# A change to a kernel

A Trainium2 kernel in Tile. Each change is traced through the code before it is run; then its result is given, and at the end why.

## The inputs

From the reference program:

~~~python
kernel_name = 'mk_seq_preln_d1_jaxref_r4_332231'
_drawn_inputs = setup_inputs
def setup_inputs(seed: int=0):
    np.random.seed(seed)
    _w = jnp.asarray
    def _L0_attn_setup():
        import jax, jax.numpy as jnp
        import numpy as np
        B, S, QD = (2, 1024, 512)
        H, D = (32, 64)
        INNER = H * D
        key = jax.random.key(seed)
        ks = jax.random.split(key, 6)
        scale = 1.0 / np.sqrt(QD)
        return {'hidden_states': jax.random.normal(ks[0], (B, S, QD), dtype=jnp.float32), 'Wq': jax.random.normal(ks[1], (QD, INNER), dtype=jnp.float32) * scale, 'Wk': jax.random.normal(ks[2], (QD, INNER), dtype=jnp.float32) * scale, 'Wv': jax.random.normal(ks[3], (QD, INNER), dtype=jnp.float32) * scale, 'Wo': jax.random.normal(ks[4], (INNER, QD), dtype=jnp.float32) * (1.0 / np.sqrt(INNER)), 'bo': jax.random.normal(ks[5], (QD,), dtype=jnp.float32) * 0.01}
    _L0_attn_in = _L0_attn_setup()
    def _L0_ffn_setup():
        import jax, jax.numpy as jnp
        import numpy as np
        E, TOP_K, D, H = (8, 2, 512, 352)
        B, S = (2, 512)
        key = jax.random.key(seed)
        ks = jax.random.split(key, 8)
        x = jax.random.normal(ks[0], (B, S, D), dtype=jnp.float32)
        gate_w = jax.random.normal(ks[1], (E, D), dtype=jnp.float32) * (1.0 / np.sqrt(D))
        gate_b = jax.random.normal(ks[2], (E,), dtype=jnp.float32) * 0.01
        bias = jnp.zeros((E,), dtype=jnp.float32)
        w1 = jax.random.normal(ks[3], (E, H, D), dtype=jnp.float32) * (1.0 / np.sqrt(D))
        b1 = jax.random.normal(ks[4], (E, H), dtype=jnp.float32) * 0.01
        w2 = jax.random.normal(ks[5], (E, D, H), dtype=jnp.float32) * (1.0 / np.sqrt(H))
        b2 = jax.random.normal(ks[6], (E, D), dtype=jnp.float32) * 0.01
        return {'x': x, 'gate_w': gate_w, 'gate_b': gate_b, 'bias': bias, 'w1': w1, 'b1': b1, 'w2': w2, 'b2': b2}
    _L0_ffn_in = _L0_ffn_setup()
    _d = {'L0_attn_hidden_states': _L0_attn_in['hidden_states'], 'L0_attn_Wq': _L0_attn_in['Wq'], 'L0_attn_Wk': _L0_attn_in['Wk'], 'L0_attn_Wv': _L0_attn_in['Wv'], 'L0_attn_Wo': _L0_attn_in['Wo'], 'L0_attn_bo': _L0_attn_in['bo'], 'L0_ffn_gate_w': _L0_ffn_in['gate_w'], 'L0_ffn_gate_b': _L0_ffn_in['gate_b'], 'L0_ffn_bias': _L0_ffn_in['bias'], 'L0_ffn_w1': _L0_ffn_in['w1'], 'L0_ffn_b1': _L0_ffn_in['b1'], 'L0_ffn_w2': _L0_ffn_in['w2'], 'L0_ffn_b2': _L0_ffn_in['b2']}
    _x0 = _d['L0_attn_hidden_states']
    _d['L0_attn_hidden_states'] = jax.random.normal(jax.random.fold_in(jax.random.key(seed), 1), (1, 2048, 512), dtype=_x0.dtype)
    del _x0
    return _d
def setup_inputs(seed=0):
    import zlib
    import numpy as np
    out = dict(_drawn_inputs(seed))
    spreads = {'L0_ffn_bias': (0.0, 0.1)}
    factors = {'L0_ffn_b1': 8.0, 'L0_ffn_b2': 8.0}
    for name, (base, spread) in spreads.items():
        noise = np.random.default_rng([zlib.crc32(name.encode()), seed]).standard_normal(out[name].shape)
        drawn = base * np.exp(spread * noise) if base else spread * noise
        out[name] = jnp.asarray(drawn.astype(out[name].dtype))
    for name, factor in factors.items():
        out[name] = (out[name] * factor).astype(out[name].dtype)
    return out
~~~

## The kernel

This version passes the check below. Parts that the changes do not touch are left out, as marked.

~~~python
from contextlib import ExitStack
from itertools import chain, repeat
import concourse.bass as bass
import concourse.tile as tile
from concourse import mybir
from concourse.bass import ds, ts
from concourse.masks import make_identity
from concourse._compat import with_exitstack
FP = mybir.dt.float32
FR = mybir.dt.float32r
BF = mybir.dt.bfloat16
I32 = mybir.dt.int32
U32 = mybir.dt.uint32
AF = mybir.ActivationFunctionType
ALU = mybir.AluOpType
AX = mybir.AxisListType
# ... lines 17 to 23 stand in the diff
    tc: tile.TileContext,
    x: bass.AP,
    wq: bass.AP,
    wk: bass.AP,
    wv: bass.AP,
    wo: bass.AP,
    bo: bass.AP,
    gate_w: bass.AP,
    gate_b: bass.AP,
    bias: bass.AP,
    w1: bass.AP,
    b1: bass.AP,
    w2: bass.AP,
    b2: bass.AP,
    out: bass.AP,
):
    nc = tc.nc
    S, C = x.shape
    INNER = wq.shape[1]
    E, HF = b1.shape
    D = 64
    CC = C // P
    NT = S // P
# ... lines 47 to 52 left out
    NH = -(-HF // P)
    HL = HF - (NH - 1) * P
    NTT = 2 * NT + E - 1
    J = NT
    EPS = 1e-5
    F1B = 2
    WARM = 10
    G1 = 9
    F1 = -(-(2 * G1 * P - E * (P - 1)) // P) // 2 * 2
    assert E * J == P and E * NT == P
# ... lines 63 to 68 stand in the diff
    const = ctx.enter_context(tc.tile_pool(name="const", bufs=1))
    fp1 = ctx.enter_context(tc.tile_pool(name="fp1", bufs=1))
    dram = ctx.enter_context(tc.tile_pool(name="dram", bufs=1, space=DRAM))
    ps = ctx.enter_context(tc.tile_pool(name="ps", bufs=2, space=PSUM))
    KB = 256
    W1N = E * CC * HF
    W2N = E * NH * C
    AREA = 2 * W1N + W2N
    area = const.tile([P, AREA], FR, name="area")
    def region(kb, n):
        return area[:, kb * KB : kb * KB + n]
    xT = [
        region(k0, 16 * KB).rearrange("p (l c s) -> p l c s", l=2, c=CC) for k0 in (0, 16, 32, 88)
    ]
    slot_s = [
        region(k0, 16 * KB).rearrange("p (c l n) -> p c l n", c=CC, l=2) for k0 in (48, 104)
    ]
    slot_n = [
        region(k0, 16 * KB).rearrange("p (c l n) -> p c l n", c=CC, l=2) for k0 in (64, 120)
    ]
    kvt = region(80, 4 * KB).rearrange("p (l a b) -> p l a b", l=2, a=PP)
    stage = region(84, 4 * KB).rearrange("p (l n) -> p l n", l=2)
    wos = [region(k0, 4 * KB).rearrange("p (l n) -> p l n", l=2) for k0 in (80, 84)]
    w1a = [
        area[:, l * W1N : (l + 1) * W1N].rearrange("p (e c h) -> p e c h", e=E, c=CC)
        for l in range(2)
    ]
    w1f = [area[:, l * W1N : (l + 1) * W1N] for l in range(2)]
    w2h = area[:, 2 * W1N :].rearrange("p (e k n) -> p e k n", e=E, k=NH)
    xnd = dram.tile([NT, P, 2, C], FR, name="xnd")
# ... lines 99 to 106 stand in the diff
        return ps.tile([P, 512], FP, tag="acc", bufs=4, name=name)
    def mm_bank(name):
        return ps.tile([P, 512], FP, tag="mm", bufs=2, name=name)
    def aux_bank(name):
        return ps.tile([P, 512], FP, tag="aux", bufs=2, name=name)
    def mm3(o, lhs, rhs, start, stop):
        (lh, ll), (rh, rl) = lhs, rhs
        first = nc.tensor.matmul(o, lh, rh, start=start, stop=False)
        nc.tensor.matmul(o, lh, rl, start=False, stop=False)
        nc.tensor.matmul(o, ll, rh, start=False, stop=stop)
        return first
    def split(hi, lo, src, on=nc.vector):
        return nc.scalar.copy(hi, src), on.tensor_sub(lo, src, hi.bitcast(FP))
    def hold(held, behind):
        after = mybir.DependencyInfo(mybir.DependencyClass.Sync, mybir.DependencyReason.SCHED_ONLY)
        for ins in held:
            tc.add_manual_dep(ins.ins, behind.ins.name, after, reason="order")
    def words(engine, o, i):
        engine.dma_start(o.bitcast(FP), i.bitcast(FP))
    ident = const.tile([P, P], FP, name="ident")
    make_identity(nc, ident)
# ... lines 128 to 136 stand in the diff
    rows = ExitStack()
    rawp = rows.enter_context(rawp)
    attn = ExitStack()
    fpb = attn.enter_context(tc.tile_pool(name="fpb", bufs=1))
    frw = attn.enter_context(tc.tile_pool(name="frw", bufs=1))
    xs = {}
    def load_x(t):
        xs[t] = fpb.tile([P, C], FP, tag="x", bufs=3, name="xt")
# ... lines 145 to 151 stand in the diff
    load_x(0)
    for c in range(CC):
        raw_load(("k", 0, c), wk[ts(c, P), ts(0, QW)])
    load_x(1)
    def norm(xt, dst):
        sm = const.tile([P, 16], FP, tag="sm", bufs=3, name="sm")
        st, mv, sd, rs = sm[:, 0:6], sm[:, 6:8], sm[:, 8:9], sm[:, 9:10]
        first = nc.vector.bn_stats(st, xt)
# ... lines 160 to 162 left out
        last = nc.vector.tensor_scalar(dst, xt, mv[:, 0:1], rs, ALU.subtract, ALU.mult)
        return first, root, last
    def norm_sums(xt, more):
        sm = const.tile([P, 16], FP, tag="sm", bufs=3, name="sm")
        total, nm = (sm[:, n : n + 1] for n in range(2))
        nc.vector.scalar_tensor_tensor(xt, more, 1.0, xt, ALU.mult, ALU.add, accum_out=total)
        nc.vector.tensor_scalar_mul(nm, total, -1.0 / C)
        return sm
    def norm_end(xt, sm, dst):
        nm, ss, sd, rs, nr = (sm[:, n : n + 1] for n in range(1, 6))
        nc.scalar.activation(dst, xt, AF.Square, bias=nm, accum_out=ss)
        nc.scalar.activation(sd, ss, AF.Sqrt, bias=eps, scale=1.0 / C)
        nc.vector.reciprocal(rs, sd)
        nc.vector.tensor_mul(nr, nm, rs)
        nc.scalar.activation(dst, xt, AF.Identity, bias=nr, scale=rs)
    def transpose4(src, name):
        tp = aux_bank(name)
        tp3 = tp.rearrange("p (c s) -> p c s", c=4)
        for c in range(4):
            nc.tensor.transpose(tp3[:, c, :], src[:, ts(c, P)], ident)
        return tp3
    xns, gacc, kts, kacc = {}, {}, {}, {}
    def a_norm(t):
        xn = fpb.tile([P, C], FP, tag="xn", bufs=3, name="xn")
        ins = norm(xs.pop(t), xn)
        tp3 = transpose4(xn, "xtp")
        b, tt = divmod(t, TT)
        ins += split(xT[b][:, 0, :, ts(tt, P)], xT[b][:, 1, :, ts(tt, P)], tp3)
        xns[t] = frw.tile([P, 2, C], FR, tag="xs", bufs=3, name="xn_hl")
        ins += split(xns[t][:, 0, :], xns[t][:, 1, :], xn)
        words(nc.sync, xnd[t], xns[t])
        return ins
    def a_xn(s):
        xns[s] = frw.tile([P, 2, C], FR, tag="xs", bufs=3, name="xn_hl")
        words(nc.sync, xns[s], xnd[s % NT])
    def xt_parts(t, c):
        b, tt = divmod(t, TT)
        return xT[b][:, 0, c, ts(tt, P)], xT[b][:, 1, c, ts(tt, P)]
    def parts(slot, c):
        return slot[:, c, 0, :], slot[:, c, 1, :]
    def a_k(s):
        j, t = divmod(s, NT)
        pk = mm_bank("pk")
        for c in range(CC):
            mm3(pk, xt_parts(t, c), parts(slot_s[j % 2], c), c == 0, c == CC - 1)
        k = frp.tile([P, 2, QW], FR, tag="kk", bufs=2, name="k")
# ... lines 209 to 216 left out
        else:
            nc.vector.scalar_tensor_tensor(kacc[j], pk, 0.0, kacc[j], ALU.max, ALU.add)
        return relu
    def a_g(s):
        j, t = divmod(s, NT)
        if t == 0:
            gacc[j] = [acc_bank(f"g{c}") for c in range(CC)]
        k, xn = kts.pop(s), xns.pop(s)
        for c in range(CC):
            mm3(
                gacc[j][c], (xn[:, 0, ts(c, P)], xn[:, 1, ts(c, P)]), (k[:, 0, :], k[:, 1, :]),
                t == 0, t == NT - 1,
            )
        if t == NT - 1:
            for c in range(CC):
                split(slot_n[1][:, c, 0, :], slot_n[1][:, c, 1, :], gacc[j][c])
    ksb = {}
    def a_kv(j):
        for p0 in range(0, PP, 2):
            pkv = aux_bank("pkv").rearrange("p (a l b) -> p a l b", a=2, l=2)
            for p in range(p0, p0 + 2):
                for c in range(CC):
                    w, g = slot_n[0][:, c], slot_n[1][:, c]
                    nc.tensor.matmul(
                        pkv[:, p - p0], w[:, 0, ts(p, P)], g[:, :, ts(p, P)],
                        start=c == 0, stop=False,
                    )
                    nc.tensor.matmul(
                        pkv[:, p - p0, 0, :], w[:, 1, ts(p, P)], g[:, 0, ts(p, P)],
                        start=False, stop=c == CC - 1,
                    )
            for r in range(0, P, D):
                o = slice(r, r + D)
                kv = fpb.tile([P, 2, D], FP, tag="kvs", bufs=1, name="kvs")[o]
                nc.scalar.copy(kv, pkv[o, :, 1, o])
# ... lines 252 to 255 left out
        ka = frw.tile([P, 2, QW], FR, tag="xs", bufs=3, name="ka")
# ... lines 257 to 260 left out
        nc.scalar.copy(ksb[j], pks)
    qs, qTs, x1s, xn2s, x2Ts, ms, pos, pgs = {}, {}, {}, {}, {}, {}, {}, {}
    def b_x1(s):
        j, t = divmod(s, NT)
        x1s[s] = fpb.tile([P, C], FP, tag="x1", bufs=4, name="x1")
        if j == 0:
            load = nc.sync.dma_start(x1s[s], x[ts(t, P), :])
# ... lines 268 to 272 left out
    def b_q(s):
        j, t = divmod(s, NT)
        pq = mm_bank("pq")
        for c in range(CC):
            mm3(pq, xt_parts(t, c), parts(slot_s[j % 2], c), c == 0, c == CC - 1)
# ... lines 278 to 280 left out
    def b_n(s):
# ... lines 282 to 286 left out
        n = rc.tile([P, HQ, 1], FP, tag="n", bufs=2, name="n")
        nc.vector.tensor_reduce(n, qk.rearrange("p (h d) -> p h d", h=HQ), AX.X, ALU.add)
# ... lines 289 to 291 left out
        nc.vector.tensor_tensor(
            qn.rearrange("p (h d) -> p h d", h=HQ), q3, n.to_broadcast([P, HQ, D]), ALU.mult
        )
        qs[s] = qn
    def b_t(s):
        tp3 = transpose4(qs.pop(s), "qtp")
        qT = frw.tile([P, 2, PP, P], FR, tag="xs", bufs=3, name="qT")
# ... lines 299 to 303 left out
    def b_m(j, p):
        if p == 0:
            ms[j] = frp.tile([P, 2, PP, P], FR, tag="kk", bufs=2, name="kv_sb")
# ... lines 307 to 312 left out
    def b_o(s):
        j, t = divmod(s, NT)
        po = acc_bank("po")
        qT = qTs.pop(s)
        for p in range(PP):
            mm3(po, (qT[:, 0, p, :], qT[:, 1, p, :]), parts(slot_n[j % 2], p), p == 0, p == PP - 1)
        pos[s] = po
    def b_add(s):
        j, t = divmod(s, NT)
        x1 = x1s.pop(s)
        nc.vector.tensor_add(x1, x1, pos.pop(s))
        yield
        nc.sync.dma_start(x1d[t], x1)
# ... lines 326 to 336 stand in the diff
        x2T = frp.tile([P, CC, P], FP, tag="kk", bufs=2, name="x2T")
        nc.scalar.copy(x2T, tp3)
        x2Ts[t] = x2T
    route = {}
    scattered, loaded = {}, {}
    def apart(ins, others):
        for other in others:
            tc.declare_no_dep(ins.ins, other.ins, reason="other rows")
    def b_g(t):
        x2T = x2Ts.pop(t)
        pg = acc_bank("pg")
        for c in range(CC):
            nc.tensor.matmul(pg[:, 0:E], x2T[:, c, :], gw[:, c, :], start=c == 0, stop=c == CC - 1)
        pgs[t] = pg
    def b_s(t):
        pg = pgs.pop(t)
        sc = rc.tile([P, E], FP, tag="sc", bufs=2, name="sc")
        nc.vector.tensor_add(sc, pg[:, 0:E], gsum)
        top = rc.tile([P, 8], FP, tag="top", bufs=2, name="top")
        nc.vector.max(top, sc)
        at = rc.tile([P, 8], U32, tag="at", bufs=2, name="at")
        nc.vector.max_index(at, top, sc)
        ef = rc.tile([P, 2, 1], FP, tag="ef", bufs=3, name="ef")
        nc.vector.tensor_copy(ef[:, :, 0], at[:, 0:2])
        mk = rc.tile([P, 2, E], BF, tag="mk", bufs=3, name="mk")
        nc.vector.tensor_tensor(
# ... lines 363 to 369 stand in the diff
        pr = acc_bank("pr")
        nc.tensor.matmul(pr[:, 0:E], upper, m_all[:, t], start=True, stop=False)
        nc.tensor.matmul(pr[:, 0:E], ones_bf, macc, start=False, stop=True)
        nc.vector.tensor_add(macc, macc, m_all[:, t])
        mr = rc.tile([P, 2, E], FP, tag="mr", bufs=2, name="mr")
        nc.vector.tensor_tensor(
            mr, mk, pr[:, 0:E].rearrange("p (a e) -> p a e", a=1).to_broadcast([P, 2, E]), ALU.mult
        )
        rk = rc.tile([P, 2, 1], FP, tag="rk", bufs=2, name="rk")
        nc.vector.tensor_reduce(rk, mr, AX.X, ALU.add)
        nc.vector.scalar_tensor_tensor(
            place[:, t, :], ef[:, :, 0], float(SB * P), rk[:, :, 0], ALU.mult, ALU.add
        )
        xn2 = xn2s.pop(t)
        for n in range(2):
            ins = nc.gpsimd.indirect_dma_start(
                xs_d[:, :], at_place(t, n), xn2, None
            )
            apart(ins, scattered.values())
            apart(ins, loaded.values())
            scattered[t, n] = ins
    def at_place(t, n):
        return bass.IndirectOffsetOnAxis(place[:, t, n : n + 1].bitcast(U32), 0)
    def b_zero():
        pz = acc_bank("pz")
        nc.tensor.matmul(pz[0:1, 0:E], ones_bf[:, 0:1], macc, start=True, stop=True)
        nc.vector.tensor_add(behind, pz[0:1, 0:E], ends)
    def b_zeros(experts):
        for e in experts:
            at = nc.values_load(
                behind[0:1, e : e + 1], engines=[mybir.EngineType.SP], min_val=0,
                max_val=(NB - 1) * P,
                skip_runtime_bounds_check_because="an expert has no more rows than there are tokens",
            )
            ins = nc.sync.dma_start(xs_d[ds(at, P), :], xs_b[NB])
# ... lines 405 to 416 stand in the diff
        nc.tensor.matmul(pw, idle[:, 0:P], idle, start=True, stop=True)
    wk0 = [
        raw_split(
            ("k", 0, c), slot_s[0][:, c, 0, :], slot_s[0][:, c, 1, :],
            nc.gpsimd if c >= 2 else nc.vector,
        )
        for c in range(CC)
# ... lines 424 to 426 left out
    hold([hi for hi, lo in wk0], n0[1])
    hold([lo for hi, lo in wk0[:2]], n0[2])
# ... lines 429 to 433 left out
    def a_step(s):
        j, t = divmod(s, NT)
        if j == 0:
            if t + 2 < NT:
                load_x(t + 2)
            if t + 1 < NT:
                ins = a_norm(t + 1)
                hold([ins[0]], normed[t][2 if t else 4])
                normed[t + 1] = ins
        if s + 1 >= NT and s + 1 < NQ * NT:
            a_xn(s + 1)
        if t == 8 and j + 1 < NQ:
            for c in range(CC):
                hold([raw_load(("k", j + 1, c), wk[ts(c, P), ts(j + 1, QW)])], k_done[s - 1])
# ... lines 448 to 453 left out
        if t == 9 and j == NQ - 1:
            for c in range(CC):
                raw_load(("q", 0, c), wq[ts(c, P), ts(0, QW)])
# ... lines 457 to 459 left out
        if t == 12:
            for c in range(CC):
                raw_load(("v", j, c), wv[ts(c, P), ts(j, QW)])
# ... lines 463 to 469 left out
        if 0 <= w < n_w1:
            if w == 0:
                hold([raw_load(("w1", 0), w1[:, ts(0, 512)])], k_done[s - 1])
            raw_split(("w1", w), stage[:, 0, :], stage[:, 1, :])
            for l in range(2):
                words(nc.sync, w1d[l][:, ts(w, 512)], stage[:, l, :])
            if w + 1 < n_w1:
                hold([raw_load(("w1", w + 1), w1[:, ts(w + 1, 512)])], k_done[s - 1])
# ... lines 478 to 484 left out
    class Late:
        def __getattr__(self, name):
            def start(*args, **kw):
                ins = getattr(nc.gpsimd, name)(*args, **kw)
                hold([ins], k_done[NC - 1])
                return ins
            return start
    pool = Late()
    ones_bf = rc.tile([P, P], BF, name="ones_bf")
    pool.memset(ones_bf, 1.0)
    ones = frw.tile([P, P], FR, name="ones")
    pool.tensor_copy(ones, ones_bf)
    upper = rc.tile([P, P], BF, name="upper")
    pool.affine_select(
        out=upper, in_=ones_bf, compare_op=ALU.is_gt, fill=0.0, base=0, pattern=[[1, P]],
# ... lines 500 to 513 stand in the diff
    nc.vector.tensor_scalar_mul(ends, iota[0:1, 0:E], float(SB * P))
    behind = rc.tile([1, E], I32, name="behind")
    e_of = rc.tile([P, 1], FP, name="e_of")
    nc.vector.tensor_scalar(e_of, part, 1.0 / E, -(E - 1) / (2.0 * E), ALU.mult, ALU.add)
    nc.vector.tensor_scalar(e_of, e_of, 12582912.0, 12582912.0, ALU.add, ALU.subtract)
    nc.vector.scalar_tensor_tensor(e_of, e_of, -float(E), part, ALU.mult, ALU.add)
    e_sb = rc.tile([P, 1], FP, name="e_sb")
    nc.vector.tensor_scalar_mul(e_sb, e_of, float(SB))
    e_bf = rc.tile([P, 1], BF, name="e_bf")
    nc.vector.tensor_copy(e_bf, e_of)
    tables = frp.tile([P, 3, P], BF, tag="hT", bufs=2, name="tables")
    same, upto, before = (tables[:, n] for n in range(3))
    nc.vector.tensor_scalar(
        same.rearrange("p (t e) -> p t e", e=E), iota8.to_broadcast([P, NT, E]), e_of, None,
        ALU.is_equal,
# ... lines 529 to 534 left out
    m01 = const.tile([P, 2], FP, name="m01")
    nc.vector.tensor_scalar(m01[:, 0:1], part, E - 0.5, None, ALU.is_lt)
    nc.vector.tensor_scalar(m01[:, 1:2], part, E - 0.5, None, ALU.is_gt)
    spare = rc.tile([1, NTT], BF, name="spare")
    nc.vector.tensor_scalar(
        spare, iota[0:1, 0:NTT], -float(2 * NT), 0.0, ALU.add, ALU.max
    )
    nc.vector.tensor_scalar_add(spare, spare, float(NB))
    macc = rc.tile([P, E], BF, name="macc")
    nc.vector.memset(macc, 0.0)
# ... lines 545 to 558 stand in the diff
    gsum = const.tile([P, E], FP, name="gsum")
    pool.tensor_add(gsum, gb[:, 0, :], gb[:, 1, :])
    gw = rc.tile([P, CC, E], FP, name="gw")
    pool.dma_start(gw, gate_w.rearrange("(c p) e -> p c e", p=P))
    bo_b = fpb.tile([P, C], FP, name="bo_b")
    pool.dma_start(bo_b, bo.partition_broadcast(P))
    b1m = const.tile([P, HF], FR, name="b1m")
    b1r = temp()[:, 0:HF]
    pool.memset(b1r, 0.0)
    for n in range(2):
        pool.dma_start(b1r[n * E : (n + 1) * E, :], b1)
    b1h = temp()[:, 0:HF]
# ... lines 571 to 573 left out
    pool.tensor_scalar(b1h, b1h, m01[:, 0:1], None, ALU.mult)
    pool.tensor_scalar(b1r, b1r, m01[:, 1:2], None, ALU.mult)
    pool.tensor_add(b1m, b1h, b1r)
    pool.memset(area[:, 80 * KB : 84 * KB].bitcast(FP), 0.0)
# ... lines 578 to 582 left out
    def load_o(j, p):
        raw_load(("o", j, p), wo[j * QW + p * P : j * QW + (p + 1) * P, :])
    def load_w1(l, e):
        n = CC * HF
        words(nc.gpsimd, w1f[l][:, e * n : (e + 1) * n], w1d[l][:, e * n : (e + 1) * n])
    NI = NTT + NTT % 2
    n_used = const.tile([1, 1], I32, name="n_used")
# ... lines 590 to 597 stand in the diff
        i0, i1 = ((0, F1), (F1, NTT))[g]
        n = i1 - i0
        pn = acc_bank("pn")
        nc.tensor.matmul(
            pn[:, 0:1], m_all.rearrange("p t e -> p (t e)"), ones_bf[:, 0:1], start=True, stop=True
        )
        n_bf = small("n_bf", BF)
        nc.vector.tensor_copy(n_bf, pn[:, 0:1])
        yield
        pc = acc_bank("pc")
        for k, w in enumerate((upto, before, same)[: 3 - g]):
            nc.tensor.matmul(pc[:, k : k + 1], w, n_bf, start=True, stop=True)
        jj = small("jj", n=2)
        nc.vector.tensor_scalar(
            jj, pc[:, 0:2], 1.0 / P, (P - 1) / (2.0 * P), ALU.mult, ALU.add
        )
        nc.vector.tensor_scalar(jj, jj, 12582912.0, 12582912.0, ALU.add, ALU.subtract)
        used = small("used")
        nc.vector.tensor_sub(used, jj[:, 0:1], jj[:, 1:2])
        if g == 0:
            full = small("full")
            nc.vector.scalar_tensor_tensor(
                full, jj[:, 1:2], -float(P), pc[:, 2:3], ALU.mult, ALU.add
            )
            nc.vector.tensor_scalar(used, full, P - 0.5, used, ALU.is_gt, ALU.mult)
        else:
# ... lines 624 to 633 stand in the diff
        nth = small("nth")
        nc.vector.tensor_copy(nth, pi[:, 0:1])
        sel = rc.tile([P, NTT - F1], BF, tag="sel", bufs=1, name="sel")[:, 0:n]
# ... lines 637 to 647 stand in the diff
            )
        else:
            nc.vector.tensor_copy(lists[:, 0, i0:i1], pe[0:1, 0:n])
            off = rc.tile([1, NTT - F1], BF, name="off")
            nc.vector.scalar_tensor_tensor(
                off, pe[0:1, 2 * n : 3 * n], 0.5, spare[:, i0:i1], ALU.is_lt, ALU.mult
            )
            nc.vector.tensor_add(lists[:, 1, i0:i1], off, pe[0:1, n : 2 * n])
# ... lines 656 to 684 stand in the diff
        return ds(
            nc.values_load(
                lists[0:1, k, i : i + 1], engines=[engine], min_val=0, max_val=most,
                skip_runtime_bounds_check_because="it is the number of an expert, or of a block",
            ),
            1,
        )
# ... lines 692 to 698 stand in the diff
            loaded[i] = ins
        xgs[i] = xg
# ... lines 701 to 712 stand in the diff
        b_x1(s + 2)
        b_q(s)
        b_n(s)
        if s == 0:
            for p in range(PP):
                load_o(0, p)
            b_w(0, 0)
# ... lines 720 to 731 left out
        if t == 4:
            for c in range(CC):
                raw_load(("q", j + 1, c), wq[ts(c, P), ts(j + 1, QW)])
        if t in (5, 6, 7, 8):
            c = t - 5
            w = slot_s[(j + 1) % 2]
            raw_split(("q", j + 1, c), w[:, c, 0, :], w[:, c, 1, :])
        if t == 9:
            for p in range(PP):
                load_o(j + 1, p)
# ... lines 742 to 747 stand in the diff
            engines={
                mybir.EngineType.PE, mybir.EngineType.DVE, mybir.EngineType.Activation,
                mybir.EngineType.SP,
            }
        )
    )
    w1_at = [
# ... lines 755 to 758 left out
    for t in range(NT):
        s = NS - NT + t
        b_q(s)
        if t >= 4:
            b_s(t - 4)
# ... lines 764 to 768 left out
        if t in (G1 + 3, G1 + 4):
            next(steps)
        b_o(s - 2)
        rest = b_norm(s - 2) if t >= 2 else b_add(s - 2)
        next(rest)
        b_t(s - 1)
        next(rest, None)
        if s + 2 < NS:
            b_x1(s + 2)
        if t >= 3:
            b_g(t - 3)
        if t in (G1 + 3, G1 + 4):
            next(steps)
        if t in (NT - 2, NT - 1):
            c_x(t - NT + 2)
# ... lines 784 to 789 stand in the diff
    rest = b_norm(NS - 2)
    next(rest)
    b_t2(NT - 3)
    b_r(NT - 4)
    next(rest, None)
    c_t(0)
    c_x(2)
    b_o(NS - 1)
    rest = b_norm(NS - 1)
    next(rest)
    b_g(NT - 3)
    b_t2(NT - 2)
    b_s(NT - 3)
    next(rest, None)
    c_t(1)
    c_x(3)
# ... lines 806 to 833 stand in the diff
        for c in range(CC):
            mm3(
                ph[:, 0:HF], (xgT[:, 0, c, :], xgT[:, 1, c, :]),
                (w1a[0][:, e, c, :], w1a[1][:, e, c, :]), c == 0, False,
            )
# ... lines 839 to 845 stand in the diff
    def h_in(i):
        hslot[i] = hbuf[:, i % HB, :]
        nc.sync.dma_start(hslot[i][:, 0:HF], hd[i])
    def c_ht(i):
        h = hslot.pop(i)
        tp = aux_bank("htp").rearrange("p (k s) -> p k s", k=4)
        for k in range(NH):
            nc.tensor.transpose(tp[:, k, :], h[:, ts(k, P)], ident)
        hT = frp.tile([P, 2, NH, P], FR, tag="hT", bufs=2, name="hT")
        split(hT[:, 0], hT[:, 1], tp[:, 0:NH, :])
        hTs[i] = hT
    pys = {}
    def c_y(i):
        e = c_e(i)
        hT = hTs.pop(i)
        py = acc_bank("py")
        for k in range(NH):
            n = P if k < NH - 1 else HL + 1
            mm3(
                py, (hT[:n, 0, k, :], hT[:n, 1, k, :]), (w2h[:n, e, k, :], w2l[:n, e, k, :]),
# ... lines 866 to 894 stand in the diff
            next(steps, None)
        c_next(i + 2)
        if 3 <= i < 7:
            b_zeros((2 * i - 6, 2 * i - 5))
# ... lines 899 to 970 stand in the diff
    )
    with tc.If(more > NE - F1):
# ... lines 973 to 998 stand in the diff
    import concourse.bacc as bacc
    from concourse.bass_utils import run_bass_kernel_spmd
    a = {n: np.asarray(v) for n, v in inputs.items()}
    x = a["L0_attn_hidden_states"]
    w1 = a["L0_ffn_w1"]
    e, h, d = w1.shape
    given = {
# ... lines 1006 to 1016 left out
        "w2": a["L0_ffn_w2"].transpose(0, 2, 1),
        "b2": a["L0_ffn_b2"],
# ... lines 1019 to 1023 left out
    for name, v in given.items():
        v = np.ascontiguousarray(v)
        arrays[f"in_{name}"] = v
        args.append(
            nc.dram_tensor(f"in_{name}", v.shape, mybir.dt.from_np(v.dtype), kind="ExternalInput").ap()
        )
    rows = _SHAPE[1] + N_TRASH
    args.append(nc.dram_tensor("out_0", (rows, _SHAPE[2]), FP, kind="ExternalOutput").ap())
# ... lines 1032 to 1035 left out
~~~

## The check

Each version is built for the chip and then run in the instruction-level simulator with its race detector on. The run must end, and the outputs must be finite and agree with the reference within bounds. A version can fail by a data race, a semaphore race, a deadlock, NaN or inf, wrong values, a read of memory that it has not written, or a refusal by the build. The simulator fills memory that was never written with NaN and refuses most reads of bytes that still belong to an earlier tile. Tile gives a tile its slot at its first write; tiles of one tag take their slots in the order in which the code first writes them, while other ready work may be reordered; a deadlock over slots is found when the kernel is built.

## Change 1, to the kernel above

~~~diff
--- before.py
+++ after.py
@@ -17,7 +17,7 @@
 PSUM = bass.MemoryType.PSUM
 DRAM = bass.MemoryType.DRAM
 P = 128
-N_TRASH = 0
+N_TRASH = 2048 + P
 @with_exitstack
 def linear_attention__then__moe_kernel(
     ctx: ExitStack,
@@ -63,6 +63,7 @@
     SB = NT + 1
     NB = E * SB
     SPARE = NTT - 2 * NT
+    CX = C + 3
     NE = NTT - 2
     H1 = 16
     YB = 4
@@ -99,8 +100,7 @@
     kvd = dram.tile([NQ, P, 2, PP, P], FR, name="kvd")
     x1d = dram.tile([NT, P, C], FP, name="x1d")
     w1d = dram.tile([2, P, W1N], FR, name="w1d")
-    xs_d = dram.tile([(NB + SPARE) * P, C], FP, name="xs_d")
-    yd = dram.tile([NTT, P, C], FP, name="yd")
+    xs_d = dram.tile([(NB + SPARE) * P, CX], FP, name="xs_d")
     xs_b = xs_d.rearrange("(b p) c -> b p c", p=P)
     hd = dram.tile([NTT, P, HF], FP, name="hd")
     def acc_bank(name):
@@ -128,9 +128,8 @@
     eps = const.tile([P, 1], FP, name="eps")
     nc.vector.memset(eps, EPS)
     nc.scalar.activation(const.tile([P, 16], FP, tag="sm", bufs=3, name="sm")[:, 0:1], eps, AF.Sqrt)
-    HB = 2
-    h_all = fp1.tile([P, HB * NH * P + C], FP, name="hbuf")
-    hbuf = h_all[:, 0 : (HB + 1) * NH * P].rearrange("p (n h) -> p n h", n=HB + 1)
+    HB = 3
+    hbuf = fp1.tile([P, HB, NH * P], FP, name="hbuf")
     rc = ctx.enter_context(tc.tile_pool(name="rc", bufs=1))
     frp = ctx.enter_context(tc.tile_pool(name="frp", bufs=1))
     rawp = tc.tile_pool(name="rawp", bufs=1, side="right")
@@ -145,7 +144,7 @@
         nc.sync.dma_start(xs[t], x[ts(t, P), :])
     raws = {}
     def raw_load(key, src):
-        raws[key] = rawp.tile([P, 512], FP, tag="raw", bufs=4, name="raw")
+        raws[key] = rawp.tile([P, CX], FP, tag="raw", bufs=4, name="raw")[:, 0:512]
         return nc.sync.dma_start(raws[key], src)
     def raw_split(key, hi, lo, on=nc.vector):
         return split(hi, lo, raws.pop(key), on)
@@ -326,11 +325,11 @@
     def b_norm(s):
         t = s % NT
         x1 = x1s.pop(s)
-        xn2 = rawp.tile([P, C], FP, tag="raw", bufs=4, name="xn2")
+        xn2 = rawp.tile([P, CX], FP, tag="raw", bufs=4, name="xn2")
         sm = norm_sums(x1, pos.pop(s))
         yield
         nc.sync.dma_start(out[ts(t, P), :], x1)
-        norm_end(x1, sm, xn2)
+        norm_end(x1, sm, xn2[:, 0:C])
         xn2s[t] = xn2
     def b_t2(t):
         tp3 = transpose4(xn2s[t], "x2tp")
@@ -363,7 +362,10 @@
             mk, iota8.to_broadcast([P, 2, E]), ef.to_broadcast([P, 2, E]), ALU.is_equal
         )
         nc.vector.tensor_add(m_all[:, t], mk[:, 0, :], mk[:, 1, :])
-        nc.vector.tensor_sub(dif[:, t : t + 1], top[:, 0:1], top[:, 1:2])
+        more = xn2s[t][:, C:CX]
+        nc.vector.tensor_sub(more[:, 0:1], top[:, 0:1], top[:, 1:2])
+        nc.vector.tensor_copy(more[:, 1:2], at[:, 0:1])
+        nc.vector.tensor_scalar_add(more[:, 2:3], part, float(S + t * P))
         route[t] = ef, mk
     def b_r(t):
         ef, mk = route.pop(t)
@@ -405,12 +407,7 @@
             apart(ins, scattered.values())
             apart(ins, loaded.values())
             scattered["zero", e] = ins
-    gates = const.tile([P, 2, NT], FP, name="gates")
-    def b_gates():
-        for n in range(2):
-            nc.scalar.activation(gates[:, n], dif, AF.Tanh, scale=0.5 - n)
-        nc.vector.tensor_scalar(gates, gates, 0.5, 0.5, ALU.mult, ALU.add)
-    idle = fp1.tile([P, C], FP, tag="f1", bufs=F1B, name="idle")[:, 0 : C // 2].bitcast(BF)
+    idle = fp1.tile([P, CX], FP, tag="f1", bufs=F1B, name="idle")[:, 0 : C // 2].bitcast(BF)
     nc.vector.memset(idle, 0.0)
     pw = aux_bank("pw")
     for _ in range(WARM):
@@ -500,14 +497,14 @@
         channel_multiplier=-1,
     )
     def temp():
-        return fp1.tile([P, C], FP, tag="f1", bufs=F1B, name="temp")
+        return fp1.tile([P, CX], FP, tag="f1", bufs=F1B, name="temp")
     def iota_fp(name, shape, pattern, base, mult, dt=FP):
         ti = temp()[:, 0 : shape[1]].bitcast(I32)
         pool.iota(ti, pattern=pattern, base=base, channel_multiplier=mult)
         tf = rc.tile(shape, dt, name=name)
         pool.tensor_copy(tf, ti)
         return tf
-    iota = iota_fp("iota", [P, NB], [[1, NB]], 0, 0, BF)
+    iota = iota_fp("iota", [P, P], [[1, P]], 0, 0, BF)
     iota8 = iota[:, 0:E].rearrange("p (a e) -> p a e", a=1)
     part = iota_fp("part", [P, 1], [[0, 1]], 0, 1)
     ends = rc.tile([1, E], FP, name="ends")
@@ -545,14 +542,14 @@
     m_all = rc.tile([P, NT, E], BF, name="m_all")
     nc.vector.memset(m_all, 0.0)
     place = const.tile([P, NT, 2], I32, name="place")
-    block_of = const.tile([P, NT, 2], FP, name="block_of")
-    dif = rc.tile([P, NT], FP, name="dif")
-    zero = temp()[:, 0:C]
-    pool.memset(zero, 0.0)
+    zero = temp()
+    pool.memset(zero[:, 0 : C + 1], 0.0)
+    pool.memset(zero[:, C + 1 : C + 2], -1.0)
+    pool.tensor_scalar(zero[:, C + 2 : CX], part, float(2 * S), None, ALU.add)
     for b in range(NB, NB + SPARE):
         pool.dma_start(xs_b[b], zero)
-    for i in range(NE, NTT):
-        pool.dma_start(yd[i], zero)
+    for b in range(NT + 1):
+        pool.dma_start(out[S + b * P : S + (b + 1) * P, :], zero[:, 0:C])
     gb = temp()[:, 0 : 2 * E].rearrange("p (l e) -> p l e", l=2)
     pool.dma_start(gb[:, 0, :], gate_b.partition_broadcast(P))
     pool.dma_start(gb[:, 1, :], bias.partition_broadcast(P))
@@ -590,8 +587,7 @@
     lists = const.tile([1, 2, NI], I32, name="lists")
     sel2 = const.tile([P, NI, 1], FR, name="sel2")
     taken = rc.tile([P, 1], FP, name="taken")
-    first_nth = rc.tile([P, 1], FP, name="first_nth")
-    nth_of = rc.tile([P, NB], BF, name="nth_of")
+    e_all = const.tile([P, NI], FP, name="e_all")
     def small(tag, dt=FP, n=1):
         return rc.tile([P, n], dt, tag=tag, bufs=2, name=tag)
     def assign(g):
@@ -624,10 +620,8 @@
             nc.vector.tensor_sub(used, used, taken)
         used_bf = small("used_bf", BF)
         nc.vector.tensor_copy(used_bf, used)
-        block_fp = small("block_fp")
-        nc.vector.tensor_add(block_fp, e_sb, jj[:, 1:2])
         block = small("block", BF)
-        nc.vector.tensor_copy(block, block_fp)
+        nc.vector.tensor_add(block, e_sb, jj[:, 1:2])
         yield
         pi = acc_bank("pi")
         nc.tensor.matmul(pi[:, 0:1], upper, used_bf, start=True, stop=True)
@@ -637,11 +631,13 @@
         nc.vector.tensor_scalar(sel, iota[:, 0:n], nth, used, ALU.is_equal, ALU.mult)
         if g == 0:
             nc.vector.tensor_scalar(taken, nth, float(F1), used, ALU.is_lt, ALU.mult)
-            nc.vector.tensor_mul(first_nth, nth, taken)
         yield
         pe = acc_bank("pe")
         for k, w in enumerate((e_bf, block, ones_bf[:, 0:1])[: 2 + g]):
             nc.tensor.matmul(pe[0:1, k * n : (k + 1) * n], w, sel, start=True, stop=True)
+        nc.tensor.matmul(
+            pe[:, 3 * n : 4 * n], e_bf.to_broadcast([P, P]), sel, start=True, stop=True
+        )
         if g == 0:
             nc.vector.tensor_copy(
                 lists[:, :, i0:i1], pe[0:1, 0 : 2 * n].rearrange("p (l n) -> p l n", l=2)
@@ -656,29 +652,13 @@
             pu = acc_bank("pu")
             nc.tensor.matmul(pu[0:1, 0:1], used_bf, ones_bf[:, 0:1], start=True, stop=True)
             nc.vector.tensor_copy(n_used, pu[0:1, 0:1])
-            nc.vector.scalar_tensor_tensor(nth, nth, float(F1), used, ALU.add, ALU.mult)
-            nth_bf = small("nth_bf", BF)
-            nc.vector.tensor_add(nth_bf, nth, first_nth)
-            nc.vector.tensor_add(used, used, taken)
-            at_block = rc.tile([P, NB], BF, tag="scratch", bufs=1, name="at_block")
-            nc.vector.tensor_scalar(at_block, iota, block_fp, used, ALU.is_equal, ALU.mult)
         po2 = mm_bank("po2")
         nc.tensor.matmul(
             po2[:, 0:n], same, sel, start=True, stop=True
         )
         nc.scalar.copy(sel2[:, i0:i1, 0], po2[:, 0:n])
+        nc.vector.tensor_copy(e_all[:, i0:i1], pe[:, 3 * n : 4 * n])
         yield
-        if g:
-            pb = acc_bank("pb")
-            nc.tensor.matmul(
-                pb[:, 0:NB], nth_bf.to_broadcast([P, P]), at_block, start=True, stop=True
-            )
-            nc.scalar.copy(nth_of, pb[:, 0:NB])
-            whole = block_of.bitcast(I32)
-            nc.vector.tensor_single_scalar(whole, place, 7, ALU.arith_shift_right)
-            nc.vector.tensor_copy(block_of, whole)
-            nc.vector.tensor_single_scalar(place, place, P - 1, ALU.bitwise_and)
-            yield
     xgs, xgTs = {}, {}
     HA = 10
     def number(k, i, engine, most):
@@ -692,7 +672,7 @@
     def c_block(i):
         return number(1, i, mybir.EngineType.SP, NB + SPARE - 1)
     def c_x(i):
-        xg = fp1.tile([P, C], FP, tag="f1", bufs=F1B, name="xg")
+        xg = fp1.tile([P, CX], FP, tag="f1", bufs=F1B, name="xg")
         ins = nc.sync.dma_start(xg, xs_b[c_block(i)].rearrange("a p c -> (a p) c"))
         if i < F1:
             apart(ins, [z for k, z in scattered.items() if k[0] == "zero" or k[0] >= G1])
@@ -701,12 +681,24 @@
     def c_t(i):
         tp3 = transpose4(xgs[i], "xgtp")
         if i < HA:
-            xgT = region(94 + 4 * (i % 3), 4 * KB).rearrange("p (l c s) -> p l c s", l=2, c=CC)
+            xgT = region(106 + 4 * (i % 3), 4 * KB).rearrange("p (l c s) -> p l c s", l=2, c=CC)
         else:
             xgT = frp.tile([P, 2, CC, P], FR, tag="kk", bufs=2, name="xgT")
         split(xgT[:, 0], xgT[:, 1], tp3)
         xgTs[i] = xgT
-        xgs.pop(i)
+        nc.vector.tensor_copy(known[:, :, i], xgs.pop(i)[:, C:CX])
+    known = const.tile([P, 3, NI], FP, name="known")
+    gates = const.tile([P, NI], FP, name="gates")
+    dest = const.tile([P, NI], I32, name="dest")
+    def c_gate(i0, i1):
+        n = i1 - i0
+        dif, e0, tok = (known[:, k, i0:i1] for k in range(3))
+        first = rc.tile([P, H1], FP, tag="first", bufs=1, name="first")[:, 0:n]
+        nc.vector.tensor_tensor(first, e0, e_all[:, i0:i1], ALU.is_equal)
+        nc.vector.scalar_tensor_tensor(dif, first, -0.5, dif, ALU.add, ALU.mult)
+        nc.scalar.activation(gates[:, i0:i1], dif, AF.Tanh)
+        nc.vector.scalar_tensor_tensor(dest[:, i0:i1], first, -float(S), tok, ALU.mult, ALU.add)
+        nc.vector.tensor_scalar(gates[:, i0:i1], gates[:, i0:i1], 0.5, 0.5, ALU.mult, ALU.add)
     NS = NQ * NT
     for s in range(NS - NT):
         j, t = divmod(s, NT)
@@ -742,6 +734,29 @@
         if t in (10, 11, 12, 13):
             b_w(j + 1, t - 10)
             b_m(j + 1, t - 10)
+    E2 = 3
+    def load_w2(e, k, w):
+        n = (NH - 1) * P
+        w = w[:, e].bitcast(FP)
+        if k < NH - 1:
+            nc.sync.dma_start(
+                w[:, 0 : NH - 1, :], w2[e, 0:n, :].rearrange("(k p) n -> p k n", p=P)
+            )
+        else:
+            nc.sync.dma_start(w[0:HL, NH - 1, :], w2[e, n:HF, :])
+            nc.sync.dma_start(w[HL : HL + 1, NH - 1, :], b2[e : e + 1, :])
+    def prep_w2(on):
+        e, k = pieces.pop(0)
+        n = P if k < NH - 1 else HL + 1
+        hi, lo = w2h[:n, e, k, :], w2l[:n, e, k, :]
+        if e < E2:
+            nc.scalar.copy(lo, hi.bitcast(FP))
+            nc.vector.tensor_sub(lo, hi.bitcast(FP), lo.bitcast(FP))
+            nc.gpsimd.tensor_sub(hi, hi.bitcast(FP), lo.bitcast(FP))
+        else:
+            nc.scalar.copy(hi, lo.bitcast(FP))
+            on.tensor_sub(lo, lo.bitcast(FP), hi.bitcast(FP))
+    pieces = [(e, k) for e in (*range(E2), *range(5, E), 3, 4) for k in range(NH)]
     ordered = ctx.enter_context(ExitStack())
     ordered.enter_context(
         tc.manual_schedule(
@@ -784,6 +799,9 @@
         for l, e, t0 in w1_at:
             if t == t0:
                 load_w1(l, e)
+    for e in range(E2):
+        for k in (0, NH - 1):
+            load_w2(e, k, w2h)
     b_s(NT - 4)
     b_t(NS - 1)
     b_o(NS - 2)
@@ -806,28 +824,12 @@
     attn.close()
     cw = ctx.enter_context(tc.tile_pool(name="cw", bufs=1, reuse_waits="tile"))
     w2l = cw.tile([P, E, NH, C], FR, name="w2l")
-    def load_w2(e):
-        n = (NH - 1) * P
-        nc.sync.dma_start(
-            w2l[:, e, 0 : NH - 1, :].bitcast(FP), w2[e, 0:n, :].rearrange("(k p) n -> p k n", p=P)
-        )
-        nc.sync.dma_start(w2l[0:HL, e, NH - 1, :].bitcast(FP), w2[e, n:HF, :])
-        nc.sync.dma_start(w2l[HL : HL + 1, e, NH - 1, :].bitcast(FP), b2[e : e + 1, :])
-    w2_order = [0, *range(3, E), 1, 2]
-    pieces = [(e, k) for e in w2_order for k in range(NH)]
-    def prep_w2(on):
-        for engine in on[: len(pieces)]:
-            e, k = pieces.pop(0)
-            n = P if k < NH - 1 else HL + 1
-            hi, lo = w2h[:n, e, k, :], w2l[:n, e, k, :]
-            nc.scalar.copy(hi, lo.bitcast(FP))
-            engine.tensor_sub(lo, lo.bitcast(FP), hi.bitcast(FP))
     nc.vector.memset(hbuf[:, :, HF:], 0.0)
     nc.vector.memset(hbuf[:, :, HF : HF + 1], 1.0)
     hTs, hslot = {}, {}
     def c_e(i):
         return number(0, i, mybir.EngineType.PE, E - 1)
-    def c_h(i, place):
+    def c_h(i):
         e = c_e(i)
         xgT = xgTs.pop(i)
         ph = mm_bank("ph")
@@ -839,7 +841,7 @@
         nc.tensor.matmul(
             ph[:, 0:HF], sel2[:, i, :].to_broadcast([P, P]), b1m, start=False, stop=True
         )
-        hslot[i] = hbuf[:, place, :]
+        hslot[i] = hbuf[:, i % HB, :]
         nc.scalar.activation(hslot[i][:, 0:HF], ph[:, 0:HF], AF.Silu)
     def h_out(i):
         nc.sync.dma_start(hd[i], hslot.pop(i)[:, 0:HF])
@@ -866,29 +868,27 @@
                 k == 0, k == NH - 1,
             )
         pys[i] = py
-    def y_out(i, ys):
-        nc.scalar.copy(ys, pys.pop(i))
-        nc.sync.dma_start(yd[i], ys)
     steps = assign(1)
     def c_next(i):
         if i < NE:
             c_t(i)
         if i + 2 < NE:
             c_x(i + 2)
-    loads = iter(w2_order)
+    loads = [(e, k) for e in (5, 6, 7, 3, 4) for k in (0, NH - 1)]
     for i in range(H1):
-        c_h(i, i % (HB + 1) if i < H1 - 3 else HB)
-        h_out(i)
+        c_h(i)
+        if i < H1 - 2:
+            h_out(i)
         if i == 0:
             b_r(NT - 3)
             b_g(NT - 2)
+            b_s(NT - 2)
             b_t2(NT - 1)
         if i == 1:
-            b_s(NT - 2)
             b_r(NT - 2)
             b_g(NT - 1)
+            b_s(NT - 1)
         if i == 2:
-            b_s(NT - 1)
             b_r(NT - 1)
             b_zero()
         if i >= 2:
@@ -899,72 +899,60 @@
         if i == 7:
             rows.close()
             yp = ctx.enter_context(tc.tile_pool(name="yp", bufs=1, side="right", reuse_waits="tile"))
-        if i == 8:
-            b_gates()
-        if i in (0, 1, 3, 5, 6, 8, 9, 11):
-            load_w2(next(loads))
-        if i >= 4:
-            prep_w2([nc.gpsimd, nc.vector])
-        if i >= H1 - 2:
-            h_in(i - H1 + 2)
-    assert not pieces
+        if i % 4 != 2 and loads:
+            load_w2(*loads.pop(0), w2l)
+        if i >= 3:
+            for on in (nc.gpsimd, nc.vector)[: len(pieces)]:
+                prep_w2(on)
+        if i == H1 - 1:
+            h_in(0)
+    assert not pieces and not loads
+    c_gate(0, H1)
     c_ht(0)
+    h_in(1)
     last_of = {
         t: max(min(F1 + 2 * t + E, 2 * (G1 - 1) + E), 2 * t + E) for t in range(NT)
     }
-    def y_tile():
-        return yp.tile([P, C], FP, tag="y", bufs=YB, name="ys")
-    def o_find(t):
-        nth = rc.tile([P, 2], FP, tag="nth2", bufs=2, name="nth2")
-        for n in range(2):
-            scratch = rc.tile([P, NB], BF, tag="scratch", bufs=1, name="scratch")
-            nc.vector.scalar_tensor_tensor(
-                scratch, iota, block_of[:, t, n : n + 1], nth_of, ALU.is_equal, ALU.mult,
-                accum_out=nth[:, n : n + 1],
-            )
-        nc.vector.scalar_tensor_tensor(place[:, t], nth, float(P), place[:, t], ALU.mult, ALU.add)
-    gathered = {}
-    def o_gather(t):
-        gathered[t] = []
-        for n in range(2):
-            gathered[t].append(y_tile())
-            nc.gpsimd.indirect_dma_start(
-                gathered[t][n], None, yd[0 : last_of[t] + 1].rearrange("i p c -> (i p) c"),
-                bass.IndirectOffsetOnAxis(place[:, t, n : n + 1].bitcast(U32), 0),
-            )
-    def o_add(t):
-        y0, y1 = gathered.pop(t)
-        nc.vector.tensor_scalar(y0, y0, gates[:, 0, t : t + 1], None, ALU.mult)
-        nc.vector.scalar_tensor_tensor(y1, y1, gates[:, 1, t : t + 1], y0, ALU.mult, ALU.add)
-        nc.gpsimd.dma_start(out[ts(t, P), :], y1, accum_op=ALU.add)
+    added, merged = {}, {}
+    def y_out(i):
+        ys = yp.tile([P, C], FP, tag="y", bufs=YB, name="ys")
+        nc.scalar.activation(ys, pys.pop(i), AF.Identity, scale=gates[:, i : i + 1])
+        added[i] = nc.gpsimd.indirect_dma_start(
+            out[:, :], bass.IndirectOffsetOnAxis(dest[:, i : i + 1].bitcast(U32), 0), ys, None,
+            compute_op=ALU.add,
+        )
+        apart(added[i], [z for k, z in added.items() if k < i])
+        apart(added[i], merged.values())
+    def merge(t):
+        merged[t] = nc.gpsimd.dma_start(
+            out[ts(t, P), :], out[S + t * P : S + (t + 1) * P, :], accum_op=ALU.add
+        )
+        apart(merged[t], [z for i, z in added.items() if i > last_of[t]])
     for i in range(H1):
+        if i + 1 < H1:
+            c_ht(i + 1)
         if i + 2 < H1:
             h_in(i + 2)
-        if i + 1 < H1:
-            c_ht(i + 1)
         c_y(i)
         if i == H1 - 1:
-            c_h(H1, 0)
+            c_h(H1)
             c_next(H1 + 2)
             c_ht(H1)
-        y_out(i, y_tile())
-        o_find(i)
-    gather_at, i = {}, H1
-    for t in range(NT - 2):
-        i = gather_at[t] = max(i, last_of[t]) + 1
+        y_out(i)
     for i in range(H1, NE):
         if i + 1 < NE:
-            c_h(i + 1, (i + 1) % 2)
+            c_h(i + 1)
+            c_gate(i, i + 1)
             c_next(i + 3)
+        else:
+            c_gate(i, i + 1)
         c_y(i)
         if i + 1 < NE:
             c_ht(i + 1)
-        y_out(i, h_all[:, HB * NH * P :])
-        for t in range(NT - 2):
-            if gather_at[t] == i:
-                o_gather(t)
-            if gather_at[t] + 1 == i:
-                o_add(t)
+        y_out(i)
+        for t in range(NT):
+            if last_of[t] + 2 == i:
+                merge(t)
     more = nc.values_load(
         n_used[0:1, 0:1], min_val=0, max_val=NTT - F1,
         skip_runtime_bounds_check_because="no more tiles than these can be in use",
@@ -973,26 +961,14 @@
         for i in range(NE, NTT):
             c_x(i)
             c_t(i)
-            c_h(i, 0)
+            c_gate(i, i + 1)
+            c_h(i)
             c_ht(i)
             c_y(i)
-            y_out(i, h_all[:, HB * NH * P :])
-    last = [t for t in range(NT) if t in gathered or t >= NT - 2]
-    x1_in = {}
-    for t in last[-2:]:
-        x1_in[t] = fp1.tile([P, C], FP, tag="f1", bufs=F1B, name="x1_in")
-        nc.sync.dma_start(x1_in[t], out[ts(t, P), :])
-    for t in last:
-        if t < NT - 2:
-            o_add(t)
-            continue
-        o_gather(t)
-    for t in last[-2:]:
-        y0, y1 = gathered.pop(t)
-        z = x1_in[t]
-        nc.vector.scalar_tensor_tensor(z, y0, gates[:, 0, t : t + 1], z, ALU.mult, ALU.add)
-        nc.vector.scalar_tensor_tensor(z, y1, gates[:, 1, t : t + 1], z, ALU.mult, ALU.add)
-        nc.sync.dma_start(out[ts(t, P), :], z)
+            y_out(i)
+    for t in range(NT):
+        if t not in merged:
+            merge(t)
 _SHAPE = (1, 2048, 512)
 def kernel(**inputs):
     import numpy as np
~~~

### Trace

1. The hunks in order:
- `N_TRASH` becomes 2176, so `out` has 4224 rows.
- `CX` = 515; `xs_d`, raw, f1 and `xn2` tiles widen; `yd` goes.
- `HB` 2 to 3; `hbuf` is [P, 3, 384].
- `b_s` writes three extra columns of `xn2`.
- `iota` narrows from 136 to 128 columns.
- `zero` gets three tail columns and fills `out` rows 2048 to 4223.
- `assign` drops the block tables and adds `e_all` from `pe`.
- `c_t` uses `region(106 + ...)` and fills `known`; `c_gate` is new.
- `load_w2` and `prep_w2` split between `w2h` and `w2l`.
- The first H1 loop changes its `hslot` places, its `h_out` condition, its `h_in` calls and the order of `b_s`.
- Scatter-add into `out` plus `merge` replaces gathering from `yd`.

2. Constants: NT = 16, E = 8, HF = 352, NH = 3, HL = 96, NTT = 39, F1 = 10, SB = 17, NB = 136, SPARE = 7, NE = 37, H1 = 16, NI = 40.

3. Who writes the three tail columns before the scatter? `b_s(t)` writes `xn2s[t][:, C:CX]`. `b_norm(t)` stores `xn2s[t]` earlier, and `b_r(t)` pops it later. For t = 14, `b_g`, `b_s` run at i = 0 and `b_r` at i = 1. For t = 15 they run at i = 1 and `b_r` at i = 2. Padding rows come from `xs_b[NB]`, whose columns are 0, -1 and 4096+p. All 515 columns have a writer.

4. Is `iota` wide enough? Its remaining readers are `iota[:, 0:E]`, `iota[0:1, 0:E]`, `iota[0:1, 0:NTT]` and `iota[:, 0:n]` with n at most 29. 128 columns cover these, and bf16 holds the numbers exactly.

5. Does `pe` fit a bank? For g = 1, n = 29, so columns 87 to 115 hold the broadcast product. For g = 0, n = 10 gives columns 30 to 39. Each matmul is a single one with `start=True`, so clearing bits changes no data, as the Trainium skill's PSUM page says. `e_all` is copied before the last yield. `known`, `gates` and `dest` are VectorE or ScalarE writes in SBUF, which are legal. `known[:, :, 0:16]` is complete before `c_gate(0, H1)`, because `c_t` has reached 17.

6. Are the destinations right? A first choice has tok - 2048, which is 0 to 2047. A second choice has 2048 to 4095, and padding has 4096+p up to 4223. The zero loop covers 17 blocks, rows 2048 to 4223. The gate is 0.5 + 0.5·tanh(±dif/2), which matches the pair of gates removed.

7. Do the weights collide with attention data? Each expert takes 6 regions of 256 elements in `w2h`: experts 0 to 2 lie at 88 to 106, experts 3 and 4 at 106 to 118, expert 5 at 118 to 124. The early `w2h` loads follow the last `b_q`. `xgT` at 106, 110, 114 (up to 118) lives for i below 10. Pieces of experts 3 and 4 are prepared from i = 12: two pieces per trip from i = 3 give 18 by i = 11. The 24 pieces finish at i = 14. The ten loads fall at i = 0, 1, 3, 4, 5, 7, 8, 9, 11, 12; (4, 0) is loaded at 11 and read at 13, (4, 2) loaded at 12 and read at 14. The asserts hold.

8. Does every `h` reach its reader? The first loop has `c_h(i)` and then `if i < H1 - 2: h_out(i)`. Trips:
- i = 0: `hbuf` slot 0, then `hd[0]` written.
- i = 7: slot 1, then `hd[7]` written.
- i = 13: slot 1, `hd[13]` written.
- i = 14: slot 2, no `h_out`.
- i = 15: slot 0, no `h_out`; then `h_in(0)`.

9. `h_in(0)` sets `hslot[0] = hbuf[:, 0 % 3, :]`, slot 0, and loads `hd[0]` there. That is the slot `c_h(15)` has just filled. Could h[15] survive elsewhere? Only `h_out` would copy it, and it is skipped. So h[15] is lost. Then `h_in(1)` takes slot 1.

10. The second loop: `if i + 1 < H1: c_ht(i + 1)`, then `if i + 2 < H1: h_in(i + 2)`. At i = 0: `c_ht(1)`, `h_in(2)` overwrites slot 2, where h[14] lay. At i = 6: `c_ht(7)`, `h_in(8)`. At i = 12: `h_in(14)` reads `hd[14]`. At i = 13: `c_ht(14)` transposes it and `h_in(15)` reads `hd[15]`.

11. Does any line write `hd[14]` or `hd[15]`? `h_out` is the only writer of `hd`, and its only call is the guarded one. Trips past H1 keep `h` in `hbuf` and do not touch `hd`. The old loop called `h_out(i)` for every i. So both blocks are never written, on every schedule and with every routing.

12. What do the reads deliver? `hd` is a fresh DRAM tile and holds the NaN fill, not a former tile's bytes. Behind `h_in(14)` lie `hbuf` slot 2, then `hT` through `c_ht(14)`, then `pys`, `ys` and the accumulate into `out` through `c_y(14)`. Real tokens lie in tile 14: 4096 assignments fill at least 32 tiles.

13. Are the merges ordered? `last_of` is 18 for t = 0, 24 for t = 3 to 8, 26 for t = 9 and 38 for t = 15. `merge(t)` runs at `last_of[t] + 2`, or after the `If` for t = 14 and 15; the adds it is held apart from belong to later tiles and other rows.

14. Padding rows need care. `apart(added[i], ...)` removes the order between adds, and two experts' last tiles both add to 4096+p. The DMA page of the Trainium skill says that unordered accumulates to one address may lose an addition. Those rows are never merged, but neighbouring `ys` slots out of four leave such adds unordered. This is a possible data race, and how the detector treats it is not shown.

15. Weighing: the missing stores of `hd[14]` and `hd[15]` are certain; the padding-row race depends on which tiles are adjacent and on the detector. The stated rule is that unwritten memory holds NaN, while refusal is stated for bytes of an earlier tile, so the unwritten read should surface as NaN at `h_in(14)` or its transpose. A report naming the unwritten read itself is the close alternative. The forecast is NaN on the way.

Verdict before the run: it produces NaN or inf (chance of passing: 4 in 100).

### Result

The version was refused by the build.

~~~text
AssertionError: dma_start(accum_op=add): each DMA descriptor would accumulate 4096 source elements, over the DGE compute engine's limit of 2048 (NEURON_ISA_TPB_DMA_MAX_CCE_ELEMENT); on TRN2 such a descriptor aborts, hangs or returns wrong sums. Pass max_dma_last_dim=8192 (bytes) or smaller to split the rows.
  line 1009, in kernel: linear_attention__then__moe_kernel(tc, *args)
  line 955, in linear_attention__then__moe_kernel: merge(t)
  line 927, in merge: merged[t] = nc.gpsimd.dma_start(
~~~

## Trying a fix

The build refuses the accumulate in `merge`: 4096 elements per descriptor against a limit of 2048. Both sides are whole contiguous blocks of `out`, 128·512 = 65536 elements, and 65536/16 = 4096, so the rows were likely joined and spread over 16 engines. The removed accumulate read rows from SBUF. A repair must bound the descriptor: `max_dma_last_dim=4 * C` gives 2048 bytes, one 512-element row. `merge` is the only printed accumulate of this form. Two faults hidden behind it are mended too: the unwritten `hd[14]` and `hd[15]` of steps 8 to 12, by storing every `h`, and the padding-row adds of step 14, by letting Tile order adds. With adds ordered, `merge` may simply follow the latest add, so its exemption goes as well.

~~~diff
--- before.py
+++ after.py
@@ -878,6 +878,5 @@
     for i in range(H1):
         c_h(i)
-        if i < H1 - 2:
-            h_out(i)
+        h_out(i)
         if i == 0:
             b_r(NT - 3)
@@ -922,11 +921,10 @@
             compute_op=ALU.add,
         )
-        apart(added[i], [z for k, z in added.items() if k < i])
         apart(added[i], merged.values())
     def merge(t):
         merged[t] = nc.gpsimd.dma_start(
-            out[ts(t, P), :], out[S + t * P : S + (t + 1) * P, :], accum_op=ALU.add
-        )
-        apart(merged[t], [z for i, z in added.items() if i > last_of[t]])
+            out[ts(t, P), :], out[S + t * P : S + (t + 1) * P, :], accum_op=ALU.add,
+            max_dma_last_dim=4 * C,
+        )
     for i in range(H1):
         if i + 1 < H1:
~~~

Descriptors of 512 elements lie under 2048. All 16 early `h` blocks are stored before they are read; `h_out(15)` reads slot 0 before `h_in(0)` refills it, so nothing is lost. Adds to shared padding rows now wait for each other, and a merge follows every earlier add. The remaining risks are SBUF space with the wider tiles, which the build may not yet have settled, and a fault in the rewritten weight or gate code. A pass is somewhat likelier than not. Chance of passing: 66 in 100.

The patched version was refused by the build.

~~~text
DOES NOT COMPILE: [INTERNAL_ERROR] [NCC_INLA001] Unhandled exception with message: === BIR verification failed ===
Reason: Instruction output is consumed by FP32r matmult I-170 but is not rounded to FP32r
Instruction: I-7007
Opcode: DMACopy
Instruction Source: (DMACopy: I-7007)Source Kernel "kernel:"File "kernel.py",line 742
Output index: 0
Argument AP:
Access Pattern: [[34816,128],[512,2],[1,512]]
Offset: 22528
Memory Location: {area_66}@SB<0,2176>(128x139264)#Internal DebugInfo: <area_66||[128, 34816]>
[cut]
~~~

### A second try, on top of the first

The descriptor refusal is gone; another fault that it hid now shows. The verifier names a DMACopy into `area` at offset 22528 = 88·256 = 2·`W1N`, with two steps of 512: `load_w2(0, 0, w2h)`, which puts raw fp32 words of `w2` where FP32r matmuls read. I-170 is not identified; its low number suggests an early attention matmul on `area`. The printed writes into `area` of the passing kernel are split outputs, copies of split data or zeros. Raw weights went to `w2l`, where `prep_w2` rounded them. So the loads of experts 0 to 2 can land in `w2l` as well, right after it is allocated, and `prep_w2` can then round from there for every expert. Experts 3 to 7 already follow this path.

~~~diff
--- before.py
+++ after.py
@@ -750,11 +750,6 @@
         n = P if k < NH - 1 else HL + 1
         hi, lo = w2h[:n, e, k, :], w2l[:n, e, k, :]
-        if e < E2:
-            nc.scalar.copy(lo, hi.bitcast(FP))
-            nc.vector.tensor_sub(lo, hi.bitcast(FP), lo.bitcast(FP))
-            nc.gpsimd.tensor_sub(hi, hi.bitcast(FP), lo.bitcast(FP))
-        else:
-            nc.scalar.copy(hi, lo.bitcast(FP))
-            on.tensor_sub(lo, lo.bitcast(FP), hi.bitcast(FP))
+        nc.scalar.copy(hi, lo.bitcast(FP))
+        on.tensor_sub(lo, lo.bitcast(FP), hi.bitcast(FP))
     pieces = [(e, k) for e in (*range(E2), *range(5, E), 3, 4) for k in range(NH)]
     ordered = ctx.enter_context(ExitStack())
@@ -800,7 +795,4 @@
             if t == t0:
                 load_w1(l, e)
-    for e in range(E2):
-        for k in (0, NH - 1):
-            load_w2(e, k, w2h)
     b_s(NT - 4)
     b_t(NS - 1)
@@ -825,4 +817,7 @@
     cw = ctx.enter_context(tc.tile_pool(name="cw", bufs=1, reuse_waits="tile"))
     w2l = cw.tile([P, E, NH, C], FR, name="w2l")
+    for e in range(E2):
+        for k in (0, NH - 1):
+            load_w2(e, k, w2l)
     nc.vector.memset(hbuf[:, :, HF:], 0.0)
     nc.vector.memset(hbuf[:, :, HF : HF + 1], 1.0)
~~~

No raw words enter `area` now; every `w2h` piece is written by `nc.scalar.copy` into FP32r, as in the passing kernel. The nine pieces of experts 0 to 2 are loaded before trip 0 and prepared from trip 3, and the piece order stands. The moved loads wait only for attention tiles whose uses come earlier in the code. The simulator has not yet run this version, so a race or wrong values in the new scatter may still appear. Chance of passing: 70 in 100.

The patched version passed the check.

The run confirms the two patches together; nothing was run on a chip. Both refusals are cured, since descriptors shrink and the weights reach `area` rounded. No run tested the `hd` stores or the ordering alone. Ordering adds protects the shared padding rows, which no `merge` reads. But adds that share no row now wait for each other too, and each `merge` also waits for adds to other rows, more order than needed. Given up are the early `w2` loads into `w2h`, and keeping h[14] and h[15] out of `hd`.

## Why change 1 failed

The rule that decides the first refusal, at most 2048 elements per accumulating descriptor, stands in the message, and the DMA page of the Trainium skill gives the same maximum for the DMA's collective-compute unit. Before the change the accumulate into `out` started from `y1`, an SBUF tile [P, 512]; one partition's row was its contiguous run, and that protected it. The scatter-add from `ys` still has such rows.

The second refusal has its own rule, stated by the verifier: an output consumed by an FP32r matmul must be rounded to FP32r. Before the change the raw words of `w2` landed only in `w2l`. A later rounding in place cannot be the whole test: `prep_w2` rounded both in `w2h` and in `w2l`, yet only the load into `area` was refused. A likely difference is that matmuls read `area` before that load as well.

On a chip. The build refuses this version, so no program exists and nothing reaches a chip.

The trace in hindsight. Step 13 is where `merge` was visited, and it asked only "Are the merges ordered?". It took the operand as legal. The printed call has DRAM on both sides, with whole rows; counting the run would have shown the excess. Step 1 listed `merge` without its shapes.

Step 7 placed the early `w2h` loads by address and time, but did not ask whether raw words may be written there. That second refusal showed once the first was gone.

Steps 8 to 12 describe another real fault: `hd[14]` and `hd[15]` have no writer. How it would show is not run, because the build stopped first. Step 15 ranked it first although a build refusal comes before any NaN. The patched version lacks it: `h_out(i)` runs on every trip of the first H1 loop.

Step 14's concern about shared padding rows, also not run alone, is met there by letting Tile order the adds.

To carry over. For every accumulating DMA, compute the contiguous elements per descriptor, after any split over the DMA engines, and compare them with the 2048-element limit before judging order or values. Count again when its source moves from SBUF rows to a whole block of DRAM, where rows can join into longer runs. When a raw load moves to another FP32r tile, ask also whether the build accepts unrounded words there.
